# A change to a kernel

A Trainium2 kernel in raw Bass. Each change is traced through the code before it is run; then its result is given, and at the end why.

## The inputs

The reference program's inputs, by name, type and shape:

~~~text
x: float32 [8, 256, 256]
cond_1024: float32 [8, 256]
L0_cond_Wx: float32 [256, 1024]
L0_cond_Wh: float32 [256, 1024]
L0_cond_b: float32 [1024]
L1_cond_Wx: float32 [256, 256]
L1_cond_Wh: float32 [256, 256]
L1_cond_b: float32 [256]
L2_cond_gate_w: float32 [768, 4]
L2_cond_gate_b: float32 [4]
L2_cond_time_w: float32 [256, 8]
L2_cond_time_b: float32 [8]
L2_cond_ew1: float32 [4, 256, 1024]
L2_cond_eb1: float32 [4, 1024]
L2_cond_ew2: float32 [4, 1024, 256]
L2_cond_eb2: float32 [4, 256]
L2_cond_sw1: float32 [256, 1024]
L2_cond_sb1: float32 [1024]
L2_cond_sw2: float32 [1024, 256]
L2_cond_sb2: float32 [256]
L3_cond_Wx: float32 [256, 1024]
L3_cond_Wh: float32 [256, 1024]
L3_cond_b: float32 [1024]
~~~

## The kernel

This version passes the check below. Parts that the changes do not touch are left out, as marked.

~~~python
from contextlib import ExitStack
import concourse.bass as bass
from concourse import mybir
F32 = mybir.dt.float32
F16 = mybir.dt.float16
I32 = mybir.dt.int32
ALU = mybir.AluOpType
ACT = mybir.ActivationFunctionType
AX_X = mybir.AxisListType.X
P = 128
HALVES = 2
GATES = 4
PARTS = 2
GATE_COLUMN = (3, 1, 0, 2)
CANDIDATE = 3
BLOCK = 32
RNN_BATCH = 2
RNN_LAG = RNN_BATCH
# ... lines 19 to 30 left out
H_SCALE = 256.0
W_TOP = 2.0 ** 14
W_LEAST = 2.0 ** -40
def cond_residual_kernel(nc, x, cond_1024, L0_Wx, L0_Wh, L0_b, L1_Wx, L1_Wh, L1_b, gate_w, gate_b, time_w, time_b,
                         ew1, eb1, ew2, eb2, sw1, sb1, sw2, sb2, L3_Wx, L3_Wh, L3_b, out):
    B, T, D = x.shape
    E, _, H = ew1.shape
    assert D == HALVES * P and B == 8 and T % BLOCK == 0 and L0_Wh.shape == (D, GATES * D)
    BLOCKS = T // BLOCK
    TOK = BLOCK * B
    COLS = HALVES * B
# ... lines 42 to 46 left out
    FILLS = HALVES * GATES // 2
    RNN_FILL = FILLS
# ... lines 49 to 54 left out
    LAID = 8
    def x_products_3_at(slot):
        fill, r = divmod(slot - PRODUCTS_SLOT_3, 2)
        return (fill, (2 * r, 2 * r + 1)) if 0 <= fill < FILLS else None
    MASKED = {1: SPANS[1], 2: SPANS[0]}
    def served(c, e):
        first, last = c * BLOCK, (c + 1) * BLOCK
        if e in MASKED:
# ... lines 63 to 65 left out
            elif a < last <= b_:
# ... lines 67 to 74 left out
    def stores_before(e, c):
        return sum(e in ACTIVE[b_] for b_ in range(c))
    DRAIN = T + RNN_LAG - 1
    SECOND = DRAIN + len(MIDDLE_ROOMS) - 1
    UNITS = SECOND + T
    L3_STEP = T - BLOCK
    def first_h3_at(s):
        n = s - L3_STEP - 2
# ... lines 83 to 89 stand in the diff
        return 4 * (x_products_3_at(slot) is not None) + 2 * (slot == 1)
    def room(u):
        if DRAIN <= u <= SECOND:
            return MIDDLE_ROOMS[u - DRAIN]
        if T <= u < DRAIN:
            return ROOM_TRAIL if u > T else 0
        return max((ROOM_FIRST if u < SECOND else ROOM_SECOND) - other_products(u), 0) if u > 0 else 0
    left = [room(u) for u in range(UNITS)]
# ... lines 98 to 111 left out
    def place_early(n, fill):
# ... lines 113 to 116 left out
        if fill is None:
# ... lines 118 to 138 left out
    def act_filled(n, fill):
        return fill // 2 + 1 if n == 0 else EARLY_FILLS * (n - 1) + fill + 4
# ... lines 141 to 153 left out
    for n in range(MMS):
        kind, q = items[n // MM_PER_ITEM]
        c = RUNS[q // GPE][0]
        unit = max(unit, BLOCK * (c + 1) + RNN_LAG + 1, EARLY_END)
# ... lines 158 to 173 left out
        last = end["down", GPE * (n + 1) - 1]
# ... lines 175 to 179 left out
    OCTETS = T // LAID
# ... lines 181 to 183 left out
    for o in range(2 * OCTETS):
# ... lines 185 to 188 left out
        for m in range(HALVES):
            window = list(range(first + LAID * (i - 1) + 1, first + LAID * i - 1))
            if o == OCTETS + 1:
                window = [u for u in window if u >= first + 3 + 2 * m]
            if o > OCTETS and i % (BLOCK // LAID) == 0:
# ... lines 194 to 207 left out
    with ExitStack() as ctx:
        def sb(name, shape, dt=F32):
            return ctx.enter_context(nc.sbuf_tensor(name, shape, dt))
        def psum(name):
            return ctx.enter_context(nc.psum_tensor(name, [P, 512], F32))
        def sem(name):
            return ctx.enter_context(nc.semaphore(name))
        wx = sb("wx", [P, HALVES, GATES * D])
        wh = sb("wh", [P, HALVES, GATES * D])
        wh16 = sb("wh16", [P, PARTS, HALVES, GATES * D], F16)
        w1 = sb("w1", [P, 2, HALVES, D])
        w1_16 = sb("w1_16", [P, PARTS, 2, HALVES, D], F16)
# ... lines 220 to 231 left out
        ident = sb("ident", [P, P])
        ones = sb("ones", [P, P])
        zeros = sb("zeros", [P, P], F16)
        table_touch = sb("table_touch", [P, 1])
        w_max = sb("w_max", [P, 3])
        w_max_of = sb("w_max_of", [P, HALVES * GATES])
        w_all = sb("w_all", [1, 3])
        w_pow = sb("w_pow", [P, 3])
# ... lines 240 to 246 stand in the diff
        xz = sb("xz", [P, 2, HALVES, BLOCK, GATES, B])
        h_seq = sb("h_seq", [P, BLOCK, HALVES, B])
        h16 = sb("h16", [P, LAID, HALVES, PARTS, B], F16)
        zs = sb("zs", [P, HALVES, GATES, B])
        cell = sb("cell", [P, HALVES, 1 + GATES, B])
        prod = sb("prod", [P, HALVES, 2, B])
        o_scaled = sb("o_scaled", [P, HALVES, B])
        tanh_c = sb("tanh_c", [P, HALVES, B])
        rnn_xz = sb("rnn_xz", [P, 2, BLOCK, HALVES, B])
        rnn_h = sb("rnn_h", [P, 2, BLOCK, HALVES, B])
        rnn_h16 = sb("rnn_h16", [P, HALVES, PARTS, B], F16)
        first_h3_sb = sb("first_h3", [P, GATES * COLS])
# ... lines 259 to 263 left out
        sum_parts = sb("sum_parts", [P, 3, 6, COLS])
        sums = sb("sums", [P, 3, COLS])
        last_sums = sb("last_sums", [P, 3, COLS])
# ... lines 267 to 269 left out
        before = sb("before", [B, E, E])
        compared = sb("compared", [B, 3, E, E])
        gtmp = sb("gtmp", [P, COLS])
        silu = sb("silu", [P, COLS])
# ... lines 274 to 277 left out
        wh16_3 = whf.bitcast(F16).rearrange("p (a k n) -> p a k n", a=PARTS, k=HALVES)
# ... lines 279 to 283 left out
        x3 = rnn_xz[:, 0].rearrange("p t h b -> p (t h b)").rearrange("p (h b t) -> p h b t", h=HALVES, b=B)
        x3_last = rnn_xz[:, 0].rearrange("p t h b -> p (t h b)").rearrange("p (i h b t) -> p i h b t", i=2, h=HALVES, b=B)
        out_rows = rnn_xz[:, 1].rearrange("p t h b -> p (t h b)").rearrange("p (j d) -> p j d", j=XTILES)
        z_banks = [[psum(f"z_half{m}_{i}") for m in range(HALVES)] for i in range(2)]
        z1 = psum("z_rnn")
# ... lines 289 to 291 left out
        bulk = [bulk0, z1]
        start_banks = [z_banks[0][0], z_banks[1][0], z_banks[1][1], z_banks[0][1]]
        top_banks = [z1[:, 0:P + 1], down_ps[:, 0:P + 1], bulk0[:, TOK:TOK + P + 1]]
        early_banks = [bulk0, down_ps, up_ps]
        assert len(early_banks) == EARLY_BANKS
        def early_bank(n, fill):
            return early_banks[EARLY_NO[n, fill] % EARLY_BANKS]
        xz_dram = nc.dram_tensor("x_products", [BLOCKS, P, EARLY_FILLS, BANK], F32, kind="Internal").ap()
        y_dram = nc.dram_tensor("expert_out", [BLOCKS, 1 + NE, P, BANK], F32, kind="Internal").ap()
# ... lines 301 to 307 stand in the diff
        high_ready, first_high, wh_split, w1_split, wh3_split, scales_ready = (
            sem(n) for n in ("high_ready", "first_high", "wh_split", "w1_split", "wh3_split", "scales_ready"))
        counted, ident_zero, ident_ready = sem("counted"), sem("ident_zero"), sem("ident_ready")
        logits_taken = sem("logits_taken")
        wh_first_in = sem("wh_first_in")
        half_b_ready = sem("half_b_ready")
        wh3_in, scale_chain, max_parts = sem("wh3_in"), sem("scale_chain"), sem("max_parts")
        unscale_ready = sem("unscale_ready")
        h0_z, h0_copied, cell_zero = sem("h0_z"), sem("h0_copied"), sem("cell_zero")
# ... lines 317 to 323 stand in the diff
        rnn_z_ready, rnn_zs_ready, rnn_tanh, rnn_h1_ready, rnn_h_ready = (
            sem(n) for n in ("rnn_z_ready", "rnn_zs_ready", "rnn_tanh", "rnn_h1_ready", "rnn_h_ready"))
        x1_part, sum_part = sem("x1_part"), sem("sum_part")
        x1_ready, up_done, hid_ready = sem("x1_ready"), sem("up_done"), sem("hid_ready")
        down_done, y_evac = sem("down_done"), sem("y_evac")
        silu_act, silu_ready, mod_ps, mod_ready, span_w_ready, sums_ready, last_sums_ready = (
            sem(n) for n in ("silu_act", "silu_ready", "mod_ps", "mod_ready", "span_w_ready", "sums_ready",
                             "last_sums_ready"))
        logits_ps, g_chain, g_shifted, g_tanh, spread_ready, wb_ps = (
            sem(n) for n in ("logits_ps", "gate_chain", "gate_shifted", "gate_tanh", "spread_ready", "wb_ps"))
        wb_ready, g_made, g_added = sem("wb_ready"), sem("g_made"), sem("g_added")
        y_loaded = [sem(f"y_loaded{e}") for e in range(NE)]
        x2_op, x2_first, x2_base, mid_ps, mid_act, mid_dve, rest_ps, rest_act = (
            sem(n) for n in ("x2_op", "x2_first", "x2_base", "mid_ps", "mid_act", "mid_dve", "rest_ps", "rest_act"))
        x3_ready, out_ps, out_ready, stored = sem("x3_ready"), sem("out_ps"), sem("out_ready"), sem("stored")
# ... lines 339 to 343 left out
        def cond_T():
            return columns("cond", COLS).rearrange("p (b h) -> p h b", h=HALVES)
        Z_COLS = GATES * PARTS * B
        assert LAID * Z_COLS == 512 and BLOCK % LAID == 0
        def z_of(step, m):
            first = step % LAID * Z_COLS
            return z_banks[step // LAID % 2][m][:, first:first + Z_COLS].rearrange("p (g a b) -> p g a b", a=PARTS, b=B)
        def fill_to(n, fill):
            if fill == RNN_FILL:
                return rnn_xz[:, n] if n < 2 else y[:, fill]
# ... lines 354 to 357 left out
        def rnn_at(s):
            t = s - RNN_LAG
# ... lines 360 to 362 left out
        def rnn_z_of(slot):
            first = slot % LAID * COLS * PARTS
            return z1[:, first:first + COLS * PARTS].rearrange("p (m a b) -> p m a b", a=PARTS, b=B)
# ... lines 366 to 374 left out
        def combine(dve, n, i):
            flat = "p t h b -> p (t h) b"
            done = combined_before(n) + i
# ... lines 378 to 384 left out
            if i > 0:
                dve.wait_ge(x2_op, done)
            if e == E:
                nc.vector.tensor_tensor(acc, base, y_back[E].rearrange(flat), ALU.add).then_inc(x2_op, 1)
            elif i % 2 == 0:
                nc.vector.tensor_tensor(part[:, a:b_].rearrange(flat), y_back[e][:, a:b_].rearrange(flat),
                                        wb[:, e, None, :].to_broadcast([P, HALVES * (b_ - a), B]),
                                        ALU.mult).then_inc(x2_op, 1)
# ... lines 393 to 395 left out
        def _(sp):
            def load_x(n):
                if n > 0:
                    sp.wait_ge(xT_ps, n)
                for j in range(XTILES):
                    half = B // XTILES
                    sp.dma_start(x_rows[:, j, :], x[half * j:half * (j + 1), n * BLOCK:(n + 1) * BLOCK, :]
                                 ).then_inc(x_in, 16)
            sp.dma_start(wh[:, 0], L0_Wh[0:P]).then_inc(wh_first_in, 16)
            sp.dma_start(wh[:, 1], L0_Wh[P:D]).then_inc(wh_in, 16)
            load_x(0)
            sp.dma_start(wx[:], L0_Wx.rearrange("(k p) n -> p k n", p=P)).then_inc(wx_in, 16)
            sp.dma_start(w1[:, 0], L1_Wx.rearrange("(k p) n -> p k n", p=P)).then_inc(w1_in, 16)
            sp.dma_start(w1[:, 1], L1_Wh.rearrange("(k p) n -> p k n", p=P)).then_inc(w1_in, 16)
            load_x(1)
            sp.dma_start(gate_w_sb[:], gate_w.rearrange("(k p) n -> p k n", p=P)).then_inc(gate_params_in, 16)
            sp.dma_start(time_w_sb[:], time_w.rearrange("(k p) n -> p k n", p=P)).then_inc(gate_params_in, 16)
            sp.dma_start(gate_b_sb[:], gate_b.rearrange("(a n) -> a n", a=1)).then_inc(gate_params_in, 16)
            sp.dma_start(time_b_sb[:], time_b.rearrange("(a n) -> a n", a=1)).then_inc(gate_params_in, 16)
            def store_experts(u):
                for n in evac_in[u]:
                    c, e = RUNS[n]
                    sp.wait_ge(y_evac, HALVES * (n + 1))
                    sp.dma_start(y_dram[c, 1 + e], y[:, e].rearrange("p t h b -> p (t h b)")).then_inc(expert_dma[e], 16)
            def load_expert_weights(s):
                e, r = divmod(s - 2, 6)
                if 0 <= e < NE and r == 0:
                    w_up = ew1[e] if e < E else sw1
                    sp.dma_start(up_w[:, e], w_up.rearrange("(k p) n -> p k n", p=P)).then_inc(expert_dma[e], 16)
                elif 0 <= e < NE and r == 3:
                    w_down = ew2[e] if e < E else sw2
                    sp.dma_start(down_w[:, e], w_down.rearrange("(j p) n -> p j n", p=P)).then_inc(expert_dma[e], 16)
            def store_fills(s):
                for n, fill, j in act_fills[s]:
                    if j == 0 or n < 2 or fill in (0, 2):
                        continue
                    i = 2 if fill == RNN_FILL else fill // 2
                    of_half = slice(2 * i, 2 * i + 1 + (i < 2))
                    sp.wait_ge(act_fill, act_filled(n, fill))
                    sp.dma_start(xz_dram[n, :, of_half].rearrange("p f c -> p (f c)"),
                                 y[:, of_half].rearrange("p e t h b -> p (e t h b)")).then_inc(fill_stored[i], 16)
            def load_xz(n):
# ... lines 438 to 444 stand in the diff
                             xz_dram[n, :, RNN_FILL]).then_inc(xz_loaded, 16)
            for s in range(T):
                n, slot = divmod(s, BLOCK)
                load_expert_weights(s)
                for k in range(1, BLOCKS - 1):
                    if s == max(xT_unit[k], 0) + 1:
                        load_x(k + 1)
                store_fills(s)
                if slot == RNN_LAG + 1 and 0 < n < BLOCKS - 1:
                    load_xz(n + 1)
                if s == L3_STEP - 1:
                    sp.dma_start(wx[:], L3_Wh.rearrange("(k p) n -> p k n", p=P)).then_inc(wh3_in, 16)
                store_experts(s)
                if s == T - 4:
                    sp.wait_ge(wh3_split, 1)
                    sp.wait_ge(h0_z, 1)
                    sp.dma_start(wx[:], L3_Wx.rearrange("(k p) n -> p k n", p=P)).then_inc(wx_in, 16)
            def load_weighted(n):
                if n > 0:
                    sp.wait_ge(x2_first, HALVES)
                    if n > 1:
                        sp.wait_ge(x2_op, combined_before(n))
                for e in ACTIVE[n][:-1]:
                    load_expert(n, e)
            def load_expert(n, e):
                sp.wait_ge(expert_dma[e], 32 + 16 * stores_before(e, n + 1))
                sp.dma_start(y_back[e].rearrange("p t h b -> p (t h b)"), y_dram[n, 1 + e]).then_inc(y_loaded[e], 16)
            def store(n):
                t = n * BLOCK
                sp.wait_ge(out_ready, n + 1)
                half = B // XTILES
                for j in range(XTILES):
                    sp.dma_start(out[half * j:half * (j + 1), t:t + BLOCK, :],
                                 out_rows[:, j, :]).then_inc(stored, 16)
            def store_last(half):
                t = (BLOCKS - 1) * BLOCK + half * HALF_BLOCK
                sp.wait_ge(out_ready, BLOCKS + 2 * half)
                sp.dma_start(out[:, t:t + HALF_BLOCK, :], out_rows[:, half, :]).then_inc(stored, 16)
            sp.wait_ge(z_ready, HALVES * z_before(T))
# ... lines 484 to 487 left out
            for s in range(T):
                n, slot = divmod(s, BLOCK)
# ... lines 490 to 499 left out
            sp.wait_ge(stored, 16 * XTILES * BLOCKS)
            for e in range(NE):
                sp.wait_ge(expert_dma[e], 32 + 16 * stores_before(e, BLOCKS))
        @block.tensor
        def _(pe):
            def mm(out_ap, lhsT, rhs, start, stop):
                return nc.tensor.matmul(out_ap, lhsT, rhs, start=start, stop=stop, skip_group_check=True)
# ... lines 507 to 510 left out
            def transposes(n, bank):
                pe.wait_ge(x_in, 16 * XTILES * (n + 1))
                for k in range(HALVES):
                    for j in range(XTILES):
                        last = nc.tensor.transpose(bank[:, (XTILES * k + j) * P:(XTILES * k + j + 1) * P],
                                                   x_rows[:, j, k * P:(k + 1) * P], ident[:])
                last.then_inc(xT_ps, 1)
            def x_product(bank, fill, r, rhs, done, first=True):
# ... lines 519 to 521 left out
                last = mm(tb(bank[:, j * TOK:(j + 1) * TOK]), wx[:, k, c:c + P], rhs[:, :, k, :],
                          k == 0 and first, k == HALVES - 1)
                if r == 2 * HALVES - 1:
                    last.then_inc(done, 1)
            def lstm_step(step, w16):
                for k in range(HALVES):
                    pe.wait_ge(h_ready, HALVES * (step - 1) + k + 1)
                    for m in range(HALVES):
                        if k == 0 and step % T in (1,) + tuple(range(LAID, T, LAID)):
                            pe.wait_ge(lay_ready, HALVES * (step // LAID) + m + 1)
                        zp = z_of(step, m).rearrange("p g a b -> p g (a b)")
                        for gate in range(GATES):
                            c = gate_column(gate, m)
                            for a in range(PARTS):
                                last = mm(zp[:, gate], w16[:, a, k, c:c + P], h16[:, (step - 1) % LAID, k].rearrange("p a b -> p (a b)"),
# ... lines 537 to 539 left out
            def first_h3(n):
                c = gate_column(n % GATES, n // GATES)
                for k in range(HALVES):
                    last = mm(bulk0[:, n * B:(n + 1) * B], wx[:, k, c:c + P], cond_T()[:, k], k == 0, k == 1)
                if n == GATES * HALVES - 1:
                    last.then_inc(h0_z, 1)
            def first_h_product(fill):
                for j in range(2):
                    c = gate_column(2 * (fill % 2) + j, fill // 2)
                    for k in range(HALVES):
                        mm(start_banks[fill][:, j * TOK:j * TOK + B], wh[:, k, c:c + P], cond_T()[:, k],
                           j == k == 0, False)
            def max_row(n):
                pe.wait_ge(w_max_ready, n + 1)
                nc.tensor.transpose(top_banks[n][0:1, 0:P], w_max[:, n:n + 1], ident[:]).then_inc(w_row_ps, 1)
            def max_spread(n):
                pe.wait_ge(w_all_ready, n + 1)
                mm(top_banks[n][:, P:P + 1], ones[0:1, :], w_all[0:1, n:n + 1], True, True).then_inc(w_top_ready, 1)
            def rnn_x_product(bank, r, rhs, first_block):
                m, k = r // HALVES, r % HALVES
                last = mm(tb(bank[:, m * TOK:(m + 1) * TOK]), w1[:, 0, k, m * P:(m + 1) * P], rhs[:, :, k, :],
                          k == 0, k == HALVES - 1 and not first_block)
                if first_block and k == HALVES - 1:
                    for j in range(HALVES):
                        last = mm(bank[:, m * TOK:m * TOK + B], w1[:, 1, j, m * P:(m + 1) * P], cond_T()[:, j],
                                  False, j == HALVES - 1)
                if r == 2 * HALVES - 1:
                    last.then_inc(fill_ps, 1)
            def rnn_x_parts(slot, parity, t, c):
                if t > 0:
                    pe.wait_ge(rnn_zs_ready, t)
# ... lines 571 to 585 stand in the diff
                    of_batch = h16[:, first:first + RNN_BATCH, k].rearrange("p t a b -> p t (a b)")
                    for m in range(HALVES):
                        for a in range(PARTS):
                            last = mm(zb[:, :, m], w1_16[:, a, 0, k, m * P:(m + 1) * P], of_batch, False, False)
                return last
            def rnn_step(slot, parity, t, c):
                if t % RNN_BATCH == 0:
                    last = rnn_x_parts(slot, parity, t, c)
                z = rnn_z_of(slot)
                if t > 0:
                    pe.wait_ge(rnn_h_ready, t)
                    for k in range(HALVES):
                        for m in range(HALVES):
                            for a in range(PARTS):
                                last = mm(z[:, m].rearrange("p a b -> p (a b)"),
                                          w1_16[:, a, 1, k, m * P:(m + 1) * P],
                                          rnn_h16[:, k].rearrange("p a b -> p (a b)"), False, k == a == 1)
                last.then_inc(rnn_z_ready, 1)
            def expert_products(u):
                here = products_in[u]
                for n in here:
                    kind, q = items[n // MM_PER_ITEM]
                    r, half = divmod(n % MM_PER_ITEM, 2)
# ... lines 609 to 613 left out
                    run, g = divmod(q, GPE)
                    c, e = RUNS[run]
                    if kind == "up":
# ... lines 617 to 623 left out
                        j, k = divmod(r, HALVES)
                        t = c * BLOCK + half * HALF_BLOCK
                        last = mm(tb(up_ps[:, j * TOK + at:j * TOK + at + size]),
# ... lines 627 to 630 left out
                    else:
# ... lines 632 to 635 left out
                        m, j = divmod(r, GROUP)
                        last = mm(down_ps[:, m * TOK + at:m * TOK + at + size],
# ... lines 638 to 642 left out
            pe.wait_ge(consts, 1)
            for n in range(WARM_PRODUCTS):
                mm(up_ps[:, 0:P], ones[:], ones[:], True, True)
            def keep_warm():
                mm(bulk0[:, 0:TOK], ones[:], wh[:, 0, 0:TOK], True, True)
# ... lines 648 to 650 left out
            nc.tensor.transpose(vec_bank[:, 0:NEARLY], early_rows[0:NEARLY, :], ident[0:NEARLY, 0:NEARLY]).then_inc(vec_ps, 1)
# ... lines 652 to 668 left out
            nc.tensor.transpose(vec_bank[:, NEARLY:NROWS], late_rows[0:late, :], ident[0:late, 0:late]).then_inc(vec_ps, 1)
            pe.wait_ge(wx_in, 16)
            pe.wait_ge(xT_ready, HALVES)
            for fill in range(FILLS):
                for r in range(2 * HALVES):
                    x_product(start_banks[fill], fill, r, x1[:, 0:BLOCK], fill_ps, False)
                if fill == 1:
                    pe.wait_ge(vec_ready, 2)
                    max_row(1)
# ... lines 678 to 683 stand in the diff
            pe.wait_ge(wh_split, 1)
            def early_products(u):
                for kind, n, fill, r in early_in[u]:
                    item = EARLY_NO[n, fill]
                    if r == 0 and item >= EARLY_BANKS:
                        n_b, fill_b = early_order[item - EARLY_BANKS]
                        if fill_b is None:
                            pe.wait_ge(xT_ready, HALVES * (n_b + 1))
                        else:
                            pe.wait_ge(act_fill, act_filled(n_b, fill_b))
                    elif r == 0 and item == 0:
                        pe.wait_ge(act_fill, act_filled(0, RNN_FILL))
                    elif r == 0 and item == 1:
                        pe.wait_ge(scales_ready, 2)
# ... lines 698 to 703 left out
                    if fill == RNN_FILL:
# ... lines 705 to 708 left out
            def fill_gap(u):
                if u == EARLY_END - 1:
                    pe.wait_ge(expert_dma[0], 32)
                    pe.wait_ge(act_fill, act_filled(*LAST_BULK))
                if EARLY_END - 1 <= u <= EARLY_END + 2:
                    for i in range((ROOM_FIRST - len(products_in[u]) - 2 * len(early_in[u])) // 2):
                        mm(bulk0[:, 0:TOK], ones[:], up_w[:, 0, 0, 0:TOK], True, True)
                if LAST_UNIT < u < UNITS - 1:
                    for i in range(3):
                        mm(up_ps[:, 0:TOK], ones[:], up_w[:, 0, 0, 0:TOK], True, True)
            LAST_UNIT = max(evac_unit.values())
            def mod_products():
                pe.wait_ge(gate_params_in, 64)
                pe.wait_ge(silu_ready, 1)
                for n in range(HALVES):
                    mm(bulk0[0:B, 0:2 * E], silu[:, n * B:(n + 1) * B], time_w_sb[:, n, :], n == 0, False)
                mm(bulk0[0:B, 0:2 * E], ones[0:1, 0:B], time_b_sb[0:1, :], False, True).then_inc(mod_ps, 1)
            logits = bulk0[0:B, 0:E]
            def logits_of_sums():
# ... lines 728 to 730 left out
                mm(logits, ones[0:1, 0:B], gate_b_sb[0:1, :], True, False)
                for n in range(3):
                    for k in range(HALVES):
                        mm(logits, sums[:, n, k * B:(k + 1) * B], span_w[:, n, k], False, False)
                for n, w in enumerate((2, 3, 2)):
                    for k in range(HALVES):
                        mm(logits, last_sums[:, n, k * B:(k + 1) * B], span_w[:, w, k], False, False)
            def zero_bank(fill):
                pe.wait_ge(consts, 2)
                pe.wait_ge(zs_ready, HALVES * z_before(T))
                mm(start_banks[fill][:].rearrange("p (n c) -> p n c", c=P), zeros[:],
                   zeros[:, None, :].to_broadcast([P, 4, P]), True, True)
            for s in range(T + RNN_LAG):
                n, slot = divmod(s, BLOCK)
                parity, lstm, last_block = n % 2, s < T, n >= BLOCKS - 1
# ... lines 746 to 748 left out
                if r is not None:
# ... lines 750 to 752 left out
                if first_h3_at(s) is not None:
                    pe.wait_ge(wh3_in, 16)
                    first_h3(first_h3_at(s))
# ... lines 756 to 763 left out
                if s == T:
                    pe.wait_ge(h0_copied, 1)
                    logits_of_sums()
                    for slot in (BLOCK - 2, BLOCK - 1):
                        for k in range(HALVES):
                            mm(logits, h_seq[:, slot, k], span_w[:, 3, k], False, False)
# ... lines 770 to 808 left out
            def out_transposes(n):
                pe.wait_ge(x3_ready, 2 * (n + 1))
                for j in range(XTILES):
                    for k in range(HALVES):
                        half = B // XTILES
                        last = nc.tensor.transpose(
                            bulk0[:, j * D + k * P:j * D + (k + 1) * P],
                            x3[:, k, half * j:half * (j + 1)].rearrange("p b t -> p (b t)"), ident[:])
                last.then_inc(out_ps, 1)
            def last_transpose(half, k, bank):
                pe.wait_ge(x3_ready, 2 * BLOCKS - 1 + half * (k + 1))
                nc.tensor.transpose(bank[:, half * D + k * P:half * D + (k + 1) * P],
                                    x3_last[:, half, k].rearrange("p b t -> p (b t)"), ident[:]).then_inc(out_ps, 1)
            for s in range(T):
                n, slot = divmod(s, BLOCK)
                parity, last_block = n % 2, n == BLOCKS - 1
# ... lines 825 to 839 left out
                if not last_block:
# ... lines 841 to 845 left out
                    if x_products_3_at(slot) is not None:
# ... lines 847 to 849 left out
                        for r in rs:
                            x_product(bulk[fill % 2], fill, r, x2[:, 1 - parity], xz_ps)
# ... lines 852 to 854 left out
            last_transpose(1, 1, z1)
        @block.scalar
        def _(act):
# ... lines 858 to 867 left out
            def lstm_gates(step):
                for m in range(HALVES):
                    act.wait_ge(zs_ready, HALVES * z_before(step) + m + 1)
                    nc.scalar.activation(cell[:, m, 1:1 + GATES].rearrange("p g b -> p (g b)"),
                                         zs[:, m].rearrange("p g b -> p (g b)"), ACT.Tanh,
                                         scale=gate_scale).then_inc(gates_ready, 1)
            def lay(o, m):
                lstm, i = divmod(o, OCTETS)
                n, at = divmod(LAID * i, BLOCK)
                if i > 1:
                    act.wait_ge(zs_ready, HALVES * z_before(LAID * (o - 1)))
                if at == 0 and lstm == 0:
                    if n == 1:
                        act.wait_ge(act_fill, act_filled(1, 3))
                    elif n > 1:
                        act.wait_ge(xz_loaded, 32 * (n - 1))
                elif n == 0 and at == LAID and lstm == 1:
                    act.wait_ge(rest_act, 2 * (m + 1))
                elif at == 0 and n > 0:
                    act.wait_ge(xz_ready, FILLS * (n - 1) + 2 * (m + 1))
                source = xz[:, n % 2, m, at:at + LAID].rearrange("p t g b -> p (t g) b")
                nc.scalar.activation(z_banks[o % 2][m][:].rearrange("p (c a b) -> p c a b", a=PARTS, b=B),
                                     source[:, :, None, :].to_broadcast([P, LAID * GATES, PARTS, B]), ACT.Identity,
                                     scale=lay_scale[:, 2 * lstm:2 * lstm + 1]).then_inc(lay_ready, 1)
            def split_high_3(gate):
                act.wait_ge(scales_ready, 3)
                cols = slice(gate * D, (gate + 1) * D)
# ... lines 895 to 900 stand in the diff
                    nc.scalar.activation(tanh_c[:, m], cell[:, m, 0], ACT.Tanh, scale=0.5).then_inc(cell_tanh, 1)
            def rnn_step(slot, parity, t, c):
                if slot == 0 and c > 1:
                    act.wait_ge(x1_ready, 2 * (c - 1))
                act.wait_ge(rnn_zs_ready, t + 1)
                nc.scalar.activation(rnn_h[:, parity, slot], rnn_zs[:], ACT.Tanh, scale=rnn_scale
                                     ).then_inc(rnn_tanh, 1)
            def expert_steps(u):
                for n in evac_in[u]:
# ... lines 910 to 914 left out
                    for m in range(HALVES):
                        bias = column("eb2", HALVES * e + m) if e < E else column("sb2", m)
                        nc.scalar.activation(y[:, e, :, m, :],
                                             down_ps[:, m * TOK:(m + 1) * TOK].rearrange("p (t b) -> p t b", b=B),
                                             ACT.Identity, bias=bias).then_inc(y_evac, 1)
                for q in gelu_in[u]:
                    act.wait_ge(up_done, q + 1)
                    run, g = divmod(q, GPE)
# ... lines 923 to 945 left out
            act.wait_ge(consts, 1)
            load_gelu_tables()
            def take_fill(n, fill, j):
                bank = early_bank(n, fill) if n > 0 else bulk0 if fill == RNN_FILL else start_banks[fill]
# ... lines 950 to 953 left out
                source = bank[:, j * TOK:(j + 1) * TOK].rearrange("p (t b) -> p t b", b=B)
                m, gate = fill // 2, 2 * (fill % 2) + j
                to = fill_to(n, fill)
                if fill == RNN_FILL:
                    last = nc.scalar.activation(to[:, :, j, :], source, ACT.Identity, bias=column("L1_b", j))
                elif gate == 0:
                    last = nc.scalar.activation(to[:, :, gate, :], source, ACT.Identity,
                                                bias=column("L0_b", HALVES * GATE_COLUMN[gate] + m))
                else:
                    at_b = HALVES * GATE_COLUMN[gate] + m
                    last = nc.scalar.activation(to[:, :, gate, :], source, ACT.Identity,
                                                bias=half_b[:, 0, at_b:at_b + 1], scale=0.5)
                if j == 1:
                    last.then_inc(act_fill, 1)
# ... lines 968 to 975 left out
            act.wait_ge(scales_ready, 1)
            for gate in range(GATES):
                cols = slice(gate * D, (gate + 1) * D)
                factor = up_scale if gate == CANDIDATE else up_half
                nc.scalar.activation(wh16[:, 0, :, cols], wh[:, :, cols], ACT.Identity, scale=factor[:, 0:1]
# ... lines 981 to 989 left out
            act.wait_ge(act_fill, act_filled(0, 2))
# ... lines 991 to 995 left out
            for j in range(2):
                take_fill(0, RNN_FILL, j)
            def split_rnn_high(which):
                act.wait_ge(scales_ready, 2)
                nc.scalar.activation(w1_16[:, 0, which], w1[:, which], ACT.Identity, scale=up_scale[:, 1:2]
                                     ).then_inc(first_high, 1)
            for s in range(T + RNN_LAG):
                n, slot = divmod(s, BLOCK)
# ... lines 1004 to 1006 left out
                if s == 1:
                    split_rnn_high(0)
                    split_rnn_high(1)
                if s == 2:
                    load_scale(rnn_scale, 1)
                if s == T - 1:
                    load_scale(gate_scale, 2)
# ... lines 1014 to 1019 stand in the diff
                for fill in act_fills[s]:
                    take_fill(*fill)
                for n_x, k in xT_in[s]:
                    take_xT(n_x, k, early_bank(n_x, None))
                if 0 <= s - L3_STEP - 16 < GATES:
                    split_high_3(s - L3_STEP - 16)
                if s == MOD_STEP:
                    nc.scalar.activation(silu[:], columns("cond", COLS), ACT.Tanh, scale=0.5).then_inc(silu_act, 1)
# ... lines 1028 to 1030 left out
            nc.scalar.activation(gs[:, 12:16], gs[:, 8:12], ACT.Tanh, scale=0.5).then_inc(g_tanh, 1)
# ... lines 1032 to 1034 left out
            def take_0(bank, fill, a, b_):
                for j in range(2):
                    m, gate = fill // 2, 2 * (fill % 2) + j
                    source = bank[:, j * TOK + a * B:j * TOK + b_ * B].rearrange("p (t b) -> p t b", b=B)
                    at_b = HALVES * GATE_COLUMN[gate] + m
                    if gate == 0:
                        last = nc.scalar.activation(xz[:, 0, m, a:b_, gate, :], source, ACT.Identity,
                                                    bias=column("L3_b", at_b))
                    else:
                        last = nc.scalar.activation(xz[:, 0, m, a:b_, gate, :], source, ACT.Identity,
                                                    bias=half_b[:, 1, at_b:at_b + 1], scale=0.5)
# ... lines 1046 to 1084 left out
        def _(dve):
# ... lines 1086 to 1094 left out
            def chain(ins):
                scaled[0] += 1
                ins.then_inc(scale_chain, 1)
                return scaled[0]
# ... lines 1099 to 1102 left out
            def top_power(n):
                one = slice(n, n + 1)
                dve.wait_ge(w_top_ready, n + 1)
                done = chain(nc.vector.tensor_scalar(w_pow[:, one], top_banks[n][:, P:P + 1], W_LEAST, None, ALU.max))
                dve.wait_ge(scale_chain, done)
                return chain(nc.vector.tensor_scalar(w_pow[:, one].bitcast(I32), w_pow[:, one].bitcast(I32), 0x7F800000,
                                                     None, ALU.bitwise_and))
            def inverse_power(n, done):
                one = slice(n, n + 1)
                dve.wait_ge(scale_chain, done)
                done = chain(nc.vector.reciprocal(w_inv[:, one], w_pow[:, one]))
                nc.vector.tensor_scalar(unscale[:, one], w_pow[:, one], 1.0 / (W_TOP * H_SCALE), None,
                                        ALU.mult).then_inc(unscale_ready, 1)
                return done
            def find_power(n):
                return inverse_power(n, top_power(n))
            def find_scales(n, done):
                one = slice(n, n + 1)
# ... lines 1121 to 1132 stand in the diff
            def gate_factor(n, gate):
                return (up_scale if gate == CANDIDATE else up_half)[:, n:n + 1]
            def start_lstm():
                nc.vector.memset(cell[:, :, 0], 0.0).then_inc(cell_zero, 1)
            def z_sum(step, slot, m):
                dve.wait_ge(z_ready, HALVES * z_before(step) + m + 1)
                nc.vector.reduce_sum(zs[:, m], z_of(step, m).rearrange("p g a b -> p g b a"),
                                     AX_X).then_inc(zs_ready, 1)
            def gate_products(step, m):
                dve.wait_ge(gates_ready, HALVES * step + m + 1)
                nc.vector.scalar_tensor_tensor(prod[:, m], cell[:, m, 2:4], 1.0, cell[:, m, 0:2], ALU.add,
                                               ALU.mult).then_inc(prod_ready, 1)
            def new_cell(step, m):
                dve.wait_ge(prod_ready, HALVES * step + m + 1)
                nc.vector.scalar_tensor_tensor(cell[:, m, 0], prod[:, m, 0], 0.5, prod[:, m, 1], ALU.mult,
                                               ALU.add).then_inc(cell_ready, 1)
            def output_gate(m):
                nc.vector.tensor_scalar(o_scaled[:, m], cell[:, m, GATES], 1.0, H_SCALE / 2, ALU.add,
                                        ALU.mult)
            def h_high(step, slot, m):
                dve.wait_ge(cell_tanh, HALVES * step + m + 1)
                nc.vector.tensor_tensor(h_seq[:, slot, m], o_scaled[:, m], tanh_c[:, m], ALU.mult).then_inc(h_parts, 1)
                nc.vector.tensor_tensor(h16[:, step % LAID, m, 0], o_scaled[:, m], tanh_c[:, m], ALU.mult).then_inc(h_parts, 1)
            def h_low(step, slot, m):
                dve.wait_ge(h_parts, PARTS * (HALVES * step + m + 1))
                nc.vector.tensor_tensor(h16[:, step % LAID, m, 1], h_seq[:, slot, m], h16[:, step % LAID, m, 0],
                                        ALU.subtract).then_inc(h_ready, 1)
            def lstm_step(step, slot, rnn):
# ... lines 1161 to 1170 left out
                if rnn is not None:
# ... lines 1172 to 1175 left out
                if rnn is not None:
                    rnn_high(*rnn)
                    rnn_low(*rnn)
            def rnn_sum(slot, parity, t, c):
                dve.wait_ge(rnn_z_ready, t + 1)
                nc.vector.reduce_sum(rnn_zs[:], rnn_z_of(slot).rearrange("p m a b -> p m b a"),
                                     AX_X).then_inc(rnn_zs_ready, 1)
            def rnn_high(slot, parity, t, c):
                dve.wait_ge(rnn_tanh, t + 1)
                nc.vector.tensor_scalar(rnn_h16[:, :, 0], rnn_h[:, parity, slot], H_SCALE, None,
                                        ALU.mult).then_inc(rnn_h1_ready, 1)
            def rnn_low(slot, parity, t, c):
                dve.wait_ge(rnn_h1_ready, t + 1)
                nc.vector.scalar_tensor_tensor(rnn_h16[:, :, 1], rnn_h[:, parity, slot], H_SCALE, rnn_h16[:, :, 0],
                                               ALU.mult, ALU.subtract).then_inc(rnn_h_ready, 1)
            def take_gate(bank, to, fill, j, bias, tokens=BLOCK):
                m, gate = fill // 2, 2 * (fill % 2) + j
                half = (None, ALU.add) if gate == 0 else (0.5, ALU.add, ALU.mult)
# ... lines 1194 to 1203 left out
            def take_xz(n, fill, parity, bias, gates=(0, 1)):
                if 0 in gates:
                    dve.wait_ge(xz_ps, FILLS * n + fill + 1)
                for j in gates:
                    last = take_gate(bulk[fill % 2], xz[:, parity, fill // 2], fill, j, bias)
                if 1 in gates:
                    last.then_inc(xz_ready, 1)
            def next_products(n, slot, parity, bias, first, per_fill):
                for gate in range(2):
                    fill, r = divmod(slot - first - gate, per_fill)
                    if 0 <= fill < FILLS and r == 0:
                        take_xz(n, fill, parity, bias, (gate,))
            side = P // 4
            nc.vector.memset(ident[:], 0.0).then_inc(ident_zero, 1)
# ... lines 1218 to 1269 left out
            def prepare_l3(i):
# ... lines 1271 to 1276 left out
                elif i == 9:
                    dve.wait_ge(h0_z, 1)
                    nc.vector.tensor_copy(first_h3_sb[:], bulk0[:, 0:GATES * COLS]).then_inc(h0_copied, 1)
# ... lines 1280 to 1301 left out
            def start_x1(c, half):
                of_block, tokens = piece(c, half)
                dve.wait_ge(h_parts, PARTS * HALVES * tokens.stop)
# ... lines 1305 to 1315 left out
            def prepare_gate(s):
                i = s - MOD_STEP
                rows_of = gate_w_sb[:].rearrange("p (n k) e -> p n k e", n=3)
                if i == 1:
                    dve.wait_ge(silu_act, 1)
                    nc.vector.scalar_tensor_tensor(gtmp[:], silu[:], 1.0, columns("cond", COLS), ALU.add,
                                                   ALU.mult).then_inc(g_chain, 1)
                    dve.wait_ge(g_chain, 1)
                    nc.vector.tensor_scalar(silu[:].rearrange("p (h b) -> p h b", h=HALVES),
                                            gtmp[:].rearrange("p (b h) -> p h b", h=HALVES), 0.5, None,
                                            ALU.mult).then_inc(silu_ready, 1)
# ... lines 1327 to 1330 left out
                elif i == 4:
                    dve.wait_ge(gate_params_in, 64)
                    nc.vector.tensor_scalar(gate_wt[:], rows_of[:, 0], 1.0 / T, None, ALU.mult).then_inc(g_chain, 1)
                elif i == 5:
                    dve.wait_ge(g_chain, 2)
                    nc.vector.scalar_tensor_tensor(span_w[:, 0], rows_of[:, 1], 1.0 / (head_n + proprio_n), gate_wt[:],
                                                   ALU.mult, ALU.add).then_inc(span_w_ready, 1)
                    nc.vector.scalar_tensor_tensor(span_w[:, 1], rows_of[:, 2], 1.0 / (wrist_n + proprio_n), gate_wt[:],
                                                   ALU.mult, ALU.add).then_inc(span_w_ready, 1)
                elif i == 6:
                    dve.wait_ge(span_w_ready, 2)
                    nc.vector.scalar_tensor_tensor(span_w[:, 2], rows_of[:, 2], 1.0 / (wrist_n + proprio_n),
                                                   span_w[:, 0], ALU.mult, ALU.add).then_inc(span_w_ready, 1)
                elif i == 7:
                    dve.wait_ge(span_w_ready, 3)
                    nc.vector.tensor_scalar(span_w[:, 3], span_w[:, 2], 1.0 / H_SCALE, None,
                                            ALU.mult).then_inc(span_w_ready, 1)
# ... lines 1348 to 1352 left out
            def last_tokens(s):
# ... lines 1354 to 1357 left out
                if s == T - 3:
                    dve.wait_ge(h_parts, PARTS * HALVES * LAST)
# ... lines 1360 to 1362 left out
                if s == T - 2:
                    dve.wait_ge(rnn_tanh, T - RNN_LAG - 1)
# ... lines 1365 to 1380 left out
            for s in range(T + RNN_LAG):
                n, slot = divmod(s, BLOCK)
                parity, lstm, last_block = n % 2, s < T, n >= BLOCKS - 1
# ... lines 1384 to 1423 left out
            nc.vector.tensor_tensor(logits, bulk0[0:B, 0:E], mod[:, 0:E], ALU.mult).then_inc(logits_taken, 1)
            dve.wait_ge(logits_taken, 1)
            done = then(nc.vector.tensor_tensor(logits, logits, mod[:, E:2 * E], ALU.add))
            dve.wait_ge(g_chain, done)
            done = then(nc.vector.reduce_max(gs[:, 40:41], logits, AX_X))
            nc.vector.tensor_tensor(gt, of_i, of_j, ALU.is_gt)
            done_eq = then(nc.vector.tensor_tensor(eq, of_i, of_j, ALU.is_equal))
            dve.wait_ge(g_chain, done)
            nc.vector.tensor_scalar(shifted, logits, gs[:, 40:41], None, ALU.subtract).then_inc(g_shifted, 1)
            dve.wait_ge(g_chain, done_eq)
            done = then(nc.vector.tensor_tensor(eq, eq, before[:], ALU.mult))
            dve.wait_ge(g_chain, done)
            done = then(nc.vector.tensor_tensor(count, gt, eq, ALU.add))
            dve.wait_ge(g_chain, done)
            done_rank = then(nc.vector.reduce_sum(rank, count, AX_X))
            dve.wait_ge(g_tanh, 1)
            done = then(nc.vector.tensor_scalar(gs[:, 32:36], gs[:, 12:16], -1.0, 1.0, ALU.mult, ALU.add))
            dve.wait_ge(g_chain, done)
            done = then(nc.vector.reciprocal(gs[:, 36:40], gs[:, 32:36]))
            dve.wait_ge(g_chain, done)
            done = then(nc.vector.scalar_tensor_tensor(score, gs[:, 12:16], 1.0, gs[:, 36:40], ALU.add, ALU.mult))
            dve.wait_ge(g_chain, done)
            done_top = then(nc.vector.scalar_tensor_tensor(top, rank, 2.0, score, ALU.is_lt, ALU.mult))
            done = then(nc.vector.reduce_sum(gs[:, 41:42], score, AX_X))
            dve.wait_ge(g_chain, done_top)
            done = then(nc.vector.reduce_sum(gs[:, 42:43], top, AX_X))
            dve.wait_ge(g_chain, done)
            done = then(nc.vector.scalar_tensor_tensor(gs[:, 43:44], gs[:, 41:42], 1e-8, gs[:, 42:43], ALU.mult, ALU.add))
            dve.wait_ge(g_chain, done)
            done = then(nc.vector.reciprocal(gs[:, 44:45], gs[:, 43:44]))
            dve.wait_ge(g_chain, done)
            nc.vector.scalar_tensor_tensor(spread[:], top[:, :, None].to_broadcast([B, E, B]), gs[:, 44:45],
                                           ident[0:B, None, 0:B].to_broadcast([B, E, B]), ALU.mult,
                                           ALU.mult).then_inc(spread_ready, 1)
# ... lines 1458 to 1472 left out
            def weigh(part_0, i):
# ... lines 1474 to 1481 left out
                nc.vector.tensor_tensor(places[part_0][i], y_back[e][:, a:b_].rearrange(flat_b),
                                        wb[:, e, None, :].to_broadcast([P, HALVES * (b_ - a), B]),
                                        ALU.mult).then_inc(g_made, 1)
# ... lines 1485 to 1497 left out
            nc.vector.tensor_copy(wb[:].rearrange("p e b -> p (e b)"), z1[:, 2 * P:2 * P + E * B]).then_inc(wb_ready, 1)
# ... lines 1499 to 1514 left out
            def take_x3(n, a, b_):
                if n > 0:
                    dve.wait_ge(out_ps, n)
                dve.wait_ge(h_parts, PARTS * HALVES * (T + n * BLOCK + b_))
# ... lines 1519 to 1523 left out
            def take_x3_last(half):
# ... lines 1525 to 1528 left out
                dve.wait_ge(h_parts, PARTS * HALVES * (2 * T - BLOCK + b_))
# ... lines 1530 to 1535 left out
            for s in range(T):
                n, slot = divmod(s, BLOCK)
                parity = n % 2
# ... lines 1539 to 1562 left out
            nc.vector.tensor_copy(out_rows[:, 1, P:D], z1[:, D + P:2 * D]).then_inc(out_ready, 1)
        @block.gpsimd
        def _(pool):
            nc.gpsimd.memset(ones[:], 1.0).then_inc(consts, 1)
            nc.gpsimd.memset(zeros[:], 0.0).then_inc(consts, 1)
# ... lines 1568 to 1586 left out
~~~

## The check

Each version is built for the chip and then run in the instruction-level simulator with its race detector on. The run must end, and the outputs must be finite and agree with the reference within bounds. A version can fail by a data race, a semaphore race, a deadlock, NaN or inf, wrong values, a read of memory that it has not written, or a refusal by the build. The simulator fills memory that was never written with NaN and refuses most reads of bytes that still belong to an earlier tile.

## Change 1, to the kernel above

~~~diff
--- before.py
+++ after.py
@@ -83,7 +83,7 @@
         return n if 0 <= n < GATES * HALVES else None
     def other_products(u):
         if u < DRAIN:
-            return 2 * (u % LAID == RNN_LAG) + (u % LAID == RNN_LAG + 4) + (first_h3_at(u) is not None)
+            return (u % RNN_BATCH == 0 and u % LAID != 4) + (first_h3_at(u) is not None)
         slot = (u - SECOND) % BLOCK
         if 1 <= u - SECOND <= FILLS:
             return 6
@@ -240,7 +240,6 @@
         w_inv = sb("w_inv", [P, 3])
         up_scale = sb("up_scale", [P, 3])
         up_half = sb("up_half", [P, 3])
-        ident_z = sb("ident_z", [P, P])
         lay_scale = sb("lay_scale", [P, 3])
         unscale = sb("unscale", [P, 3])
         x_rows = sb("x_rows", [P, XTILES, D])
@@ -301,7 +300,7 @@
         early_rows_in, late_rows_in, x_in, wx_in, wh_in, w1_in, gate_params_in = (
             sem(n) for n in ("early_rows_in", "late_rows_in", "x_in", "wx_in", "wh_in", "w1_in", "gate_params_in"))
         expert_dma = [sem(f"expert_dma{e}") for e in range(NE)]
-        consts = sem("consts")
+        consts, z1_zero = sem("consts"), sem("z1_zero")
         vec_ps, vec_ready = sem("vec_ps"), sem("vec_ready")
         w_max_ready, w_row_ps, w_all_ready, w_top_ready = (
             sem(n) for n in ("w_max_ready", "w_row_ps", "w_all_ready", "w_top_ready"))
@@ -317,7 +316,7 @@
         xT_ps, xT_ready, xz_ps, xz_ready = sem("xT_ps"), sem("xT_ready"), sem("xz_ps"), sem("xz_ready")
         fill_ps, act_fill, dve_fill, xz_loaded = sem("fill_ps"), sem("act_fill"), sem("dve_fill"), sem("xz_loaded")
         fill_stored = [sem(f"fill_stored{i}") for i in range(STORES)]
-        lay_ready = sem("lay_ready")
+        lay_ready, rnn_lay_ready = sem("lay_ready"), sem("rnn_lay_ready")
         z_ready, zs_ready, gates_ready, prod_ready, cell_ready, cell_tanh, h_parts, h_ready = (
             sem(n) for n in ("z_ready", "zs_ready", "gates_ready", "prod_ready", "cell_ready",
                              "cell_tanh", "h_parts", "h_ready"))
@@ -438,7 +437,7 @@
                 for i in range(STORES):
                     sp.wait_ge(fill_stored[i], 16 * (n - 1))
                 sp.wait_ge(lay_ready, HALVES * (BLOCK // LAID) * (n - 1))
-                sp.wait_ge(rnn_z_ready, BLOCK * (n - 1))
+                sp.wait_ge(rnn_lay_ready, BLOCK // LAID * (n - 1))
                 sp.dma_start(xz[:, n % 2].rearrange("p m t g b -> p (m t g b)"),
                              xz_dram[n, :, 0:FILLS].rearrange("p f c -> p (f c)")).then_inc(xz_loaded, 16)
                 sp.dma_start(rnn_xz[:, n % 2].rearrange("p t h b -> p (t h b)"),
@@ -571,15 +570,7 @@
                 if t == T - RNN_BATCH:
                     pe.wait_ge(h_ready, HALVES * T)
                 if slot % LAID == 0:
-                    if slot == 0 and c == 0:
-                        pe.wait_ge(act_fill, act_filled(0, RNN_FILL))
-                    elif slot == 0 and c == 1:
-                        pe.wait_ge(act_fill, act_filled(1, RNN_FILL))
-                    elif slot == 0:
-                        pe.wait_ge(xz_loaded, 32 * (c - 1))
-                    out_z = z1[:].rearrange("p (n a b) -> p n a b", a=PARTS, b=B)[:, 0:LAID * HALVES, 0]
-                    mm(out_z, ident_z[:], rnn_xz[:, parity, slot:slot + LAID].rearrange("p t m b -> p (t m) b"),
-                       True, False)
+                    pe.wait_ge(rnn_lay_ready, t // LAID + 1)
                 first = slot % LAID
                 zb = z1[:].rearrange("p (n m c) -> p n m c", m=HALVES, c=PARTS * B)[:, first:first + RNN_BATCH]
                 for k in range(HALVES):
@@ -678,6 +669,10 @@
                 if fill == 2:
                     transposes(1, up_ps)
             max_spread(1)
+            pe.wait_ge(consts, 2)
+            pe.wait_ge(scales_ready, 1)
+            mm(z1[:].rearrange("p (n c) -> p n c", c=P), zeros[:], zeros[:, None, :].to_broadcast([P, 4, P]), True,
+               True).then_inc(z1_zero, 1)
             pe.wait_ge(w1_in, 32)
             for r in range(2 * HALVES):
                 rnn_x_product(bulk0, r, x1[:, 0:BLOCK], True)
@@ -895,6 +890,21 @@
                 factor = up_scale if gate == CANDIDATE else up_half
                 nc.scalar.activation(wh16_3[:, 0, :, cols], wx[:, :, cols], ACT.Identity, scale=factor[:, 2:3]
                                      ).then_inc(high_ready, 1)
+            def rnn_lay(t):
+                c, slot = divmod(t, BLOCK)
+                if t == 0:
+                    act.wait_ge(z1_zero, 1)
+                    act.wait_ge(scales_ready, 2)
+                else:
+                    act.wait_ge(rnn_zs_ready, t)
+                if slot == 0 and c < 2:
+                    act.wait_ge(act_fill, act_filled(c, RNN_FILL))
+                elif slot == 0:
+                    act.wait_ge(xz_loaded, 32 * (c - 1))
+                source = rnn_xz[:, c % 2, slot:slot + LAID].rearrange("p t m b -> p (t m) b")
+                nc.scalar.activation(z1[:, 0:LAID * COLS * PARTS].rearrange("p (n a b) -> p n a b", a=PARTS, b=B),
+                                     source[:, :, None, :].to_broadcast([P, LAID * HALVES, PARTS, B]), ACT.Identity,
+                                     scale=lay_scale[:, 1:2]).then_inc(rnn_lay_ready, 1)
             def lstm_cell(step):
                 for m in range(HALVES):
                     act.wait_ge(cell_ready, HALVES * step + m + 1)
@@ -1014,6 +1024,8 @@
                 r = rnn_at(s)
                 if r is not None:
                     rnn_step(*r)
+                if (s + 1 - RNN_LAG) % LAID == 0 and s + 1 - RNN_LAG < T:
+                    rnn_lay(s + 1 - RNN_LAG)
                 if s < T:
                     for octet in lays_in[s]:
                         lay(*octet)
@@ -1121,12 +1133,7 @@
                 dve.wait_ge(scale_chain, done)
                 chain(nc.vector.tensor_scalar(up_scale[:, one], w_inv[:, one], W_TOP, None, ALU.mult))
                 chain(nc.vector.tensor_scalar(up_half[:, one], w_inv[:, one], W_TOP / 2, None, ALU.mult))
-                scale = W_TOP * H_SCALE if n == 1 else W_TOP * H_SCALE / 2
-                last = nc.vector.tensor_scalar(lay_scale[:, one], w_inv[:, one], scale, None, ALU.mult)
-                if n == 1:
-                    done = chain(last)
-                    dve.wait_ge(scale_chain, done)
-                    last = nc.vector.tensor_scalar(ident_z[:], ident[:], lay_scale[:, one], None, ALU.mult)
+                last = nc.vector.tensor_scalar(lay_scale[:, one], w_inv[:, one], W_TOP * H_SCALE / 2, None, ALU.mult)
                 last.then_inc(scales_ready, 1)
             def split_low(factor, w, w16):
                 return nc.vector.scalar_tensor_tensor(w16[:, 1], w, factor, w16[:, 0], ALU.mult, ALU.subtract)
~~~

### Trace

1. Diff in order.
 - `other_products`: the matmul count at u%8 goes from {2:2, 6:1} to {0:1, 2:1, 6:1}.
 - `ident_z` is dropped.
 - Semaphores `z1_zero` and `rnn_lay_ready` are added.
 - `load_xz` waits on `rnn_lay_ready` instead of `rnn_z_ready`.
 - `rnn_x_parts` loses three data waits and the identity matmul, and gains a wait on `rnn_lay_ready`.
 - The PE prologue gains a 512-column zero matmul into `z1`.
 - ScalarE gains `rnn_lay`, which reads `rnn_xz` and writes `z1` columns 0..255.
 - The ScalarE loop calls it at s+1-2 divisible by 8.
 - `find_scales` gives `lay_scale[:, 1]` half its old value.

2. Shapes. COLS = 2*8 = 16, so `LAID * COLS * PARTS` = 8*16*2 = 256 columns. Split as (n a b) with a=2, b=8, n is 16. The source `rnn_xz[:, c % 2, slot:slot + LAID]` is [128, 8, 2, 8], merged to 16 by 8 and broadcast to [128, 16, 2, 8]. `rnn_z_of` starts a slot at slot%8*32 and reads (m a b), so n = 2t+m matches. The output is fp32 in PSUM within one bank, and ScalarE may write that. The scale is a [P,1] fp32 column.

3. Values. The old path put x times W_TOP*H_SCALE/w_pow in part a=0. Part a=1 had its bits cleared by start=True and was overwritten by the first product. The new path puts half in each of two parts, and `rnn_sum` adds over a, giving the full value again. Is `lay_scale[:, 1]` used elsewhere in print? `lay` takes `2 * lstm`, that is columns 0 and 2 only.

4. Would later matmuls add onto data that ScalarE wrote? The Trainium skill's PSUM page says ScalarE writes neither set nor clear `has_written`. It also says a matmul without `first_mm` adds only where the bit is set. The zero matmul has lhsT `zeros[:]` of 128 columns and rhs broadcast to [P, 4, P], so it writes 512 columns on all four quadrants with start=True and sets every bit. After it, products into `z1` during the first pass are `rnn_x_parts` with False, False and `rnn_step` with False. `rnn_x_product` goes to `bulk0`, and early fills go to `bulk0`, `down_ps` and `up_ps`. No printed start=True hits `z1` until the first recurrence is over. Bits stay set for all octets.

5. The zero matmul's neighbours. `z1` is also `top_banks[0]`, which DVE reads in `top_power(0)`. PE now waits `scales_ready` 1, incremented by `find_scales(0)`, which works from `w_inv`, made from `w_pow`, made from that PSUM read, with `scale_chain` waits between. So the read has completed. `zeros` is written by gpsimd's second memset, covered by `consts` 2. Could the new PE wait stall DVE? The matmuls that scale 0 needs, and also `max_spread(1)`, stand before it. DVE prologue lines 1218 to 1269 are left out; nothing printed makes scale 0 depend on the later `rnn_x_product`. ScalarE also waits `scales_ready` 1 before its `wh16` work.

6. `find_scales(1)` drops `chain(last)` and its wait. Are `up_scale[:, 1]` and `up_half[:, 1]` still complete when `scales_ready` reaches 2? They are earlier DVE instructions than the incrementing one. The tensor-engine page states that ScalarE/VectorE queues are strict FIFO, and the VectorE page describes a flush before the next op starts. Scale 0 now has exactly the same sequence. `chain` returns a running count, so later targets follow automatically.

7. First trip. ScalarE s=1: `split_rnn_high` twice, then 1+1-2=0, so `rnn_lay(0)` waits `z1_zero` 1, `scales_ready` 2 and `act_filled(0, 4)` = 3. Block 0's RNN fill was issued before the loop on this same engine. It writes `z1`; `rnn_lay_ready`=1. PE at s=2, t=0 waits for t//8+1 = 1. No circle: the zero matmul is before PE's `wh_split` wait.

8. Middle trip. s=9: ScalarE does `rnn_step` for t=7, which waits `rnn_zs_ready` 8, then `rnn_lay(8)` waits 8 too. All DVE reads of slots 0..7 are complete, and PE writes to them precede those reads through `rnn_z_ready`. PE's next `z1` write is the batch t=8,9, behind `rnn_lay_ready` 2. DVE's next read needs `rnn_z_ready` 9. Thus no two engines share the bank. Batch t=2,3 inside an octet still has `rnn_zs_ready` >= 2.

9. Block borders. s=33: `rnn_lay(32)` waits `act_filled(1, 4)` = 8 on ScalarE's own semaphore. Could that fill stand later in ScalarE's own order, a deadlock? It must be in `act_fills[s]` for s<=32, as `rnn_lay` precedes that loop at s=33. `lay` at o=4 already waits `act_filled(1, 3)` = 7 within the window 25..30, and fill 4 is the next fill of block 1 by count. The placing code is partly left out, but blocks' early fills start at the first units, so unit 33 is remote. For c=2, at s=65, the wait is `xz_loaded` 32, the value that ScalarE's first lay of block 2 already awaited.

10. `load_xz(n)` overwrites `rnn_xz[:, n % 2]`, last read for block n-2. Lays of blocks 0..n-2 number 4(n-1), and the wait is `BLOCK // LAID * (n - 1)` = 4(n-1). For n=2 that is 4, after block 0's fourth lay at s=25. SP issues it at s=35. Could two loads mix on `xz_loaded`? `load_xz(n+1)` needs 4n lays, while the lay that awaits load n is number 4n+1. In issue terms this equals the old pairing of `rnn_z_ready` 32n with the PE wait at t=32n. ScalarE's earlier `lay` has also met the same threshold before s=32c+1. The new wait adds no new overlap with increments.

11. Last trip. s=T-7 calls `rnn_lay(T-8)`; s=T+1 gives T, excluded by `< T`. Total lays T/8, and PE's last target is (T-8)//8+1 = T/8. Later `x3` and `out_rows` reuse `rnn_xz`, written after `h_parts` of the second pass; those depend on `cell_tanh` from ScalarE instructions queued after all lays.

12. Removed PE waits on `act_fill` and `xz_loaded`: did they protect a bank? Early item 0 on `bulk0` has its own `act_filled(0, RNN_FILL)` wait, and item 1 waits `scales_ready` 2. The matmul that read `rnn_xz` is gone, so nothing on PE reads it in the first pass.

13. `other_products` still sums to 3 per octet, shifting one matmul from u%8=2 to u%8=0. Fills and expert items may move a unit; their waits are computed from the same tables. Asserts on placement in left-out lines cannot be checked. `ident_z` has no other printed use.

14. Weighing. The riskiest new access is ScalarE's write to `z1` between PE accumulation and DVE reads. It is closed by `act.wait_ge(rnn_zs_ready, t)` before and `pe.wait_ge(rnn_lay_ready, t // LAID + 1)` after, with the bits set by the zero matmul. Remaining doubt is the hidden schedule. The forecast is that it passes.

Verdict before the run: it passes the check (chance of passing: 88 in 100).

### Result

The version failed with a semaphore race.

~~~text
SemaphoreRace: Activation (I-25791) waits for semaphore $146 xz_loaded >= 128, which can be met by SP (I-168) (incremented it to 112), SP (I-169) (incremented it to 128) and also by SP (I-179) (incremented it to 144), SP (I-180) (incremented it to 160): on hardware the wait may pass after either.
~~~

## Trying a fix

Each `load_xz` adds 32 to `xz_loaded`, so 112 and 128 come from `load_xz(5)`, 144 and 160 from `load_xz(6)`. Activation awaits 128 in `lay` of step 160 and in `rnn_lay(160)`. `load_xz(6)` now needs `rnn_lay_ready` 20, given by `rnn_lay(152)`; with `lay_ready` 40, both precede those waits. The replaced wait, `rnn_z_ready` 160, followed PE's LSTM step 160 at s=160, hence that step's lay and load 5. Replacing it removed this order; step 10 wrongly cleared it. Earlier blocks were likely ordered by SP's other waits.

A repair can put load n after load n-1's increments or their waits. One more `rnn_lay_ready` count does so: the first lay of block n-1 follows both waits on Activation. Every block shares this line.

~~~diff
--- before.py
+++ after.py
@@ -438,5 +438,5 @@
                     sp.wait_ge(fill_stored[i], 16 * (n - 1))
                 sp.wait_ge(lay_ready, HALVES * (BLOCK // LAID) * (n - 1))
-                sp.wait_ge(rnn_lay_ready, BLOCK // LAID * (n - 1))
+                sp.wait_ge(rnn_lay_ready, BLOCK // LAID * (n - 1) + 1)
                 sp.dma_start(xz[:, n % 2].rearrange("p m t g b -> p (m t g b)"),
                              xz_dram[n, :, 0:FILLS].rearrange("p f c -> p (f c)")).then_inc(xz_loaded, 16)
~~~

`load_xz(6)` now awaits count 21, which `rnn_lay(160)` gives after its own wait for 128, so 144 and 160 are ordered after it. The new risk is a deadlock: SP at s=163 waits for Activation's s=161, which needs `rnn_zs_ready` 160, nearly the old threshold, and no printed SP work behind the load is needed first. The last load's count exists. A hidden fault in left-out lines remains possible, but a pass is likely. Chance of passing: 88 in 100.

The patched version passed the check.

The run confirms that the reported race is gone and that the later gate does not deadlock; the patched version was not run on a chip. The patch cures the fault and keeps the change. By the printed waits, one more `lay_ready` count would also do; that was not run. The cause's "followed PE's LSTM step 160 at s=160" rests on left-out loop lines, as does "Earlier blocks were likely ordered".

## Why change 1 failed

Where a wait counts DMA increments, an increment that it did not count is safe only if it is ordered after that wait or after the increments that the wait counted. The Trainium skill's DMA page agrees: DMAs in flight on one semaphore can fill each other's count. Before the change, t=159 on PE needed the tanh of t=158, at ScalarE's s=160, likely after octet 20. A chip could read stale `xz` if load 5 were late; not run.

The trace in hindsight. Step 10 went wrong. It asked "Could two loads mix on `xz_loaded`?" and closed with "In issue terms this equals the old pairing of `rnn_z_ready` 32n with the PE wait at t=32n" and "adds no new overlap".

The numbers match, but the events do not. The old count carried a chain through `rnn_h_ready` and `rnn_tanh` to ScalarE; the new one stops at ScalarE's s=153. Step 10 itself noted that the awaiting lay is number 4n+1 while the load needs 4n. That is the gap, and it was taken as harmless.

It also noted that `lay` meets the same threshold earlier, without asking whether SP is ordered after that wait. The call `rnn_lay(s + 1 - RNN_LAG)` standing before `for octet in lays_in[s]`, with the printed window, pointed to it, although the window's `first` is not printed.

Step 14 carries the miss on: it names only the hidden schedule as the remaining doubt, while the changed gate and the waits on `xz_loaded` stood in printed lines.

To carry over. When a producer's gate before a DMA on a shared counting semaphore is changed, check that the DMA is still ordered, by this gate or another, after every consumer wait on the previous count or after the increments which that wait counted, and list what the old gate ordered transitively. Proving that the buffer's old data was read is not enough.
